# A change to a kernel

A Trainium2 kernel in raw Bass. Each change is traced through the code before it is run; then its result is given, and at the end why.

## The inputs

From the reference program:

~~~python
kernel_name = 'mk_perceiver_d1_seqx_r4_b1bd10'
~~~

The reference program's inputs, by name, type and shape:

~~~text
x: float32 [32, 64, 256]
ctx_1024: float32 [32, 1601, 256]
L0_xattn_ws_w: float32 [256, 4096]
L0_xattn_sa_wq: float32 [256, 256]
L0_xattn_sa_wk: float32 [256, 256]
L0_xattn_sa_wv: float32 [256, 256]
L0_xattn_qa_q: float32 [64, 256]
L0_xattn_qa_wk: float32 [256, 256]
L0_xattn_qa_wv: float32 [256, 256]
L0_xattn_mn_w: float32 [64, 256]
L0_xattn_hn_w: float32 [64, 256]
L0_attn_Wq: float32 [256, 256]
L0_attn_bq: float32 [256]
L0_attn_Wk1: float32 [256, 256]
L0_attn_bk1: float32 [256]
L0_attn_Wk2: float32 [256, 256]
L0_attn_bk2: float32 [256]
L0_attn_Wv1: float32 [256, 256]
L0_attn_bv1: float32 [256]
L0_attn_Wv2: float32 [256, 256]
L0_attn_bv2: float32 [256]
L0_attn_g1: float32 [16]
L0_attn_g2: float32 [16]
L0_attn_g3: float32 [16]
L0_attn_g4: float32 [16]
L0_attn_ln_g: float32 [256]
L0_attn_ln_b: float32 [256]
L0_attn_Wo: float32 [256, 256]
L0_attn_bo: float32 [256]
L0_ffn_router_weight: float32 [8, 256]
L0_ffn_router_bias: float32 [8]
L0_ffn_gate_up_proj: float32 [8, 1024, 256]
L0_ffn_gate_up_proj_bias: float32 [8, 1024]
L0_ffn_down_proj: float32 [8, 256, 512]
L0_ffn_down_proj_bias: float32 [8, 256]
~~~

## The kernel

This version passes the check below. Parts that the changes do not touch are left out, as marked.

~~~python
import concourse.bass as bass
from concourse import mybir
from contextlib import ExitStack
F32 = mybir.dt.float32
F32R = mybir.dt.float32r
ALU = mybir.AluOpType
ACT = mybir.ActivationFunctionType
AX = mybir.AxisListType
P = 128
B, S, D = 32, 64, 256
CTX = 1601
STRIDE, WIN = 8, 16
NWIN = (CTX + STRIDE - (CTX - WIN) % STRIDE - WIN) // STRIDE + 1
BF = STRIDE * D
NROW = 112
NREST = 96
NBLK = NROW + NREST
NT = 202
# ... lines 19 to 21 left out
CT = CF // P
FT = WIN * D // P
DK = D // P
# ... lines 25 to 27 left out
H = 16
HD = D // H
E = 8
ROWS = B * S
LN_EPS = 1e-5
RMS_EPS = 1.1920929e-07
def cross_attention(nc, io, rows, mean, rstd, ident):
    ctx = ExitStack()
    def sb(name, shape, dt=F32):
        return ctx.enter_context(nc.sbuf_tensor(name, shape, dt))
    def pb(name):
        return ctx.enter_context(nc.psum_tensor(name, [P, 512], F32))
    def sem(name):
        return ctx.enter_context(nc.semaphore(name))
    with ctx:
# ... lines 43 to 52 left out
        w_hi = [sb(f"w_hi{i}", [P, 2, CT, 2, S], F32R) for i in range(2)]
        w_lo = [sb(f"w_lo{i}", [P, 2, CT, 2, S], F32R) for i in range(2)]
# ... lines 55 to 71 left out
        stat = sb("stat", [P, 6])
        mv = sb("mv", [P, 2])
        std = sb("std", [P, 4])
        inv = sb("inv", [P, 3])
# ... lines 76 to 105 left out
        turned = sem("turned")
# ... lines 107 to 127 left out
        def _(sp):
# ... lines 129 to 170 left out
        def _(pool):
            tiles = [n_raw[0][NREST:NROW, 1, :, :], n_raw[1][NREST:NROW, 1, :, :], prob[:, :], ident[:, :]]
# ... lines 173 to 183 left out
        def need(eng, name, t, back=0):
            if not (isinstance(t, int) and t < back):
                eng.wait_ge(s[name], t + 1 - back)
        def row(t):
            return rows[:, bass.ds(t, 1), :].rearrange("p o d -> p (o d)")
        def fold_targets(side, i):
            if side == "g":
                j, = i
                at = slice(8 * (j % 2), 8 * (j % 2) + 8)
# ... lines 193 to 204 left out
        def _(act):
# ... lines 206 to 335 left out
        def _(dve):
# ... lines 337 to 342 left out
            def split_t(t, c):
                dve.wait_ge(t_hi_done, CH * t + (c + 1))
                dve.tensor_tensor(t_lo[c % 2][:, :, :], t_raw[c % 2][:, :, :], t_hi[c % 2][:, :, :].bitcast(F32),
                                  ALU.subtract).then_inc(t_lo_done, 1)
            def split_n(t, c, b):
                dve.wait_ge(n_hi_done, 2 * CH * t + (2 * c + b + 1))
                dve.tensor_tensor(n_lo[b][:, :, :], n_raw[c % 2][:, :, b, :], n_hi[b][:, :, :].bitcast(F32),
                                  ALU.subtract).then_inc(n_lo_done, 1)
            def copy_w(t, c, b):
                dve.wait_ge(w_hi_done, 2 * CH * t + (2 * c + b + 1))
                dve.tensor_tensor(w_lo[c % 2][:, :, :, b, :].rearrange("p h k q -> p k h q"),
                                  ps_v[b][:, :].rearrange("p (k h q) -> p k h q", k=CT, h=2),
                                  w_hi[c % 2][:, :, :, b, :].bitcast(F32).rearrange("p h k q -> p k h q"),
                                  ALU.subtract).then_inc(w_lo_done, 1)
            def softmax(t):
# ... lines 358 to 360 left out
                dve.tensor_tensor(score[0:S, :], ps_s[0:S, 0:NWIN], other[0:S, :], ALU.add).then_inc(added, 1)
                dve.tensor_tensor(score[S:P, :], ps_s[S:P, NT + 1:NT + 1 + NWIN], other[S:P, :],
                                  ALU.add).then_inc(added, 1)
# ... lines 364 to 366 left out
                dve.tensor_scalar(ntop[:, :], top[:, :], -SCALE, None, ALU.mult).then_inc(ntop_done, 1)
            def copy_pt(t):
                dve.wait_ge(exp_done, t + 1)
                dve.reciprocal(rden[:, bass.ds(t, 1)], den[:, :]).then_inc(rden_done, 1)
                dve.wait_ge(pt_hi_done, t + 1)
                dve.tensor_tensor(pt_lo[:, :, :, :, :].rearrange("p k b h q -> p (k b h q)"),
                                  ps_p[0:NROW, :],
                                  pt_hi[:, :, :, :, :].bitcast(F32).rearrange("p k b h q -> p (k b h q)"),
                                  ALU.subtract).then_inc(pt_lo_done, 1)
            def norm_a(t):
                dve.wait_ge(x_landed, 5 * 16)
                need(dve, "mu", t, back=1)
                dve.bn_stats(stat[:, :], row(t)).then_inc(s["st0"], 1)
                dve.wait_ge(x_landed, 5 * 16)
                need(dve, "st0", t)
                dve.bn_aggr(mv[:, :], stat[:, :]).then_inc(s["mv0"], 1)
            def norm_b(t):
                need(dve, "sd1", t)
                need(dve, "sd0", t)
                dve.reciprocal(inv[:, 0:2], std[:, 0:2]).then_inc(s["iv"], 1)
                need(dve, "iv", t)
                dve.tensor_scalar(hn[:, :], row(t), mv[:, 0:1], inv[:, 1:2], ALU.subtract, ALU.mult).then_inc(s["h"], 1)
# ... lines 389 to 391 left out
                dve.tensor_tensor(hn[:, :], hn[:, :], memw[:, :], ALU.add).then_inc(s["hs"], 1)
            def norm_c(t):
                need(dve, "sd2", t)
                dve.reciprocal(inv[:, 2:3], std[:, 2:3]).then_inc(s["iv2"], 1)
# ... lines 396 to 399 left out
                dve.tensor_tensor(row(t), row(t), memw[:, :], ALU.add).then_inc(s["x1"], 1)
                dve.wait_ge(x_landed, 5 * 16)
                need(dve, "x1", t)
                dve.bn_stats(stat[:, :], row(t)).then_inc(s["st1"], 1)
                dve.wait_ge(x_landed, 5 * 16)
                need(dve, "st1", t)
                dve.bn_aggr(mv[:, :], stat[:, :]).then_inc(s["mv1"], 1)
            def norm_d(t):
                need(dve, "mv1", t)
                dve.tensor_copy(mean[:, bass.ds(t, 1)], mv[:, 0:1]).then_inc(s["mu"], 1)
                need(dve, "sd3", t)
                dve.reciprocal(rstd[:, bass.ds(t, 1)], std[:, 3:4]).then_inc(s["rs"], 1)
# ... lines 412 to 453 left out
        def _(pe):
            pe.wait_ge(qa_landed, 48)
            for m in range(DK):
                for k in range(DK):
                    mm = pe.matmul(ps_a[:, m * S:(m + 1) * S], qa_wk[:, k, m * P:(m + 1) * P], qa_q[:, k, :],
                                   start=k == 0, stop=k == DK - 1)
            mm.then_inc(a1_ready, 1)
            pe.wait_ge(a1_copied, 1)
            for n, j, side, i in fold_banks():
# ... lines 463 to 466 left out
                tiles = range(8) if side == "g" else range(2 * i[1], 2 * i[1] + 2)
                rhs = a1 if side == "g" else qa_wv
                width = S if side == "g" else D
                for o, f in enumerate(tiles):
                    for k in range(DK):
                        mm = pe.matmul(ps_fold[n % 4][:, o * width:(o + 1) * width], ws[:, j % 2, k, f * P:(f + 1) * P],
                                       rhs[:, k, :], start=k == 0, stop=k == DK - 1)
                mm.then_inc(fold_ready, 1)
            def scores(t, c):
# ... lines 476 to 478 left out
                for k in range(CT):
                    ft = c * CT + k
                    prods = hi_lo_products(g_hi, g_lo, t_hi[c % 2], t_lo[c % 2])
                    for i, (a, b) in enumerate(prods):
                        mm = pe.matmul(ps_s[:, 0:2 * NT], a[:, ft, :, :], b[:, k, :],
                                       start=ft == 0 and i == 0, stop=ft == CH * CT - 1 and i == 2)
                mm.then_inc(scores_done, 1)
            def blocks(t, c, b):
# ... lines 487 to 492 left out
                for kt in range(2):
                    for x, y in hi_lo_products(pt_hi, pt_lo, n_hi[b], n_lo[b]):
                        mm = pe.matmul(ps_w[b][:, :], x[:, kt, b, :, :], y[:, kt, :], start=i == 0, stop=i == 5)
                        i += 1
                mm.then_inc(pw_done, 1)
            def turn(t, c, b):
                pe.wait_ge(pw_copied, 2 * CH * t + (2 * c + b + 1))
                if not (isinstance(t, int) and t == 0 and c == 0):
                    pe.wait_ge(w_lo_done, 2 * CH * t + (2 * c + b - 1))
                for ft in range(CT):
                    mm = pe.transpose(ps_v[b][:, ft * P:(ft + 1) * P], pw[b][:, ft * P:(ft + 1) * P], ident[:, :])
                mm.then_inc(turned, 1)
            def values(t, c, h):
# ... lines 506 to 509 left out
                for k in range(CT):
                    ft = h * CH * CT + c * CT + k
                    for i, (x, y) in enumerate(hi_lo_products(w_hi[c % 2], w_lo[c % 2], v_hi, v_lo)):
                        mm = pe.matmul(ps_m[:, 0:D], x[:, h, k, :, :], y[:, ft, :],
                                       start=c == 0 and h == 0 and k == 0 and i == 0,
                                       stop=c == CH - 1 and h == 1 and k == CT - 1 and i == 2)
                if h:
                    mm.then_inc(mem_done, 1)
            def transpose_prob(t):
# ... lines 519 to 521 left out
                for kt in range(2):
                    for h in range(2):
                        mm = pe.transpose(ps_p[0:NROW, :].rearrange("p (k b h q) -> p k b h q", k=2, b=2, h=2)
                                          [:, kt, :, h, :],
                                          prob[:, 1 - h + kt * NROW:1 - h + (kt + 1) * NROW], ident[:, :])
                mm.then_inc(pt_ready, 1)
# ... lines 528 to 532 left out
            def step(t, last):
                first = isinstance(t, int) and t == 0
                for c in range(CH):
# ... lines 536 to 545 left out
                    turn(t, c, 0)
# ... lines 547 to 550 left out
                    turn(t, c, 1)
# ... lines 552 to 559 left out
            with pe.Fori(1, PAIRS - 1) as t:
                step(t, False)
            step(PAIRS - 1, True)
            for h in range(2):
                values(PAIRS - 1, CH - 1, h)
            for i in range(2):
                norm_sum(PAIRS - 1, i)
def latent_attention(nc, io, rows, mean, rstd, ident, xt_hi, xt_lo, logits):
    ctx = ExitStack()
    def sb(name, shape, dt=F32):
        return ctx.enter_context(nc.sbuf_tensor("a_" + name, shape, dt))
    def two(name, shape, dt=F32):
        return [sb(f"{name}{i}", shape, dt) for i in range(2)]
    def pb(name):
        return ctx.enter_context(nc.psum_tensor("a_" + name, [P, 512], F32))
    def sem(name):
# ... lines 576 to 582 stand in the diff
        w_hi = sb("w_hi", [P, DK, 6 * D], F32R)
        w_lo = sb("w_lo", [P, DK, 6 * D], F32R)
        wr_raw = sb("wr_raw", [P, DK, E])
        wr_hi = sb("wr_hi", [P, DK, E], F32R)
        wr_lo = sb("wr_lo", [P, DK, E], F32R)
        NB = 5 * D + E
# ... lines 589 to 595 stand in the diff
        inv = sb("inv", [P, 1])
        fstat = sb("fstat", [P, 6])
# ... lines 598 to 626 stand in the diff
        bo_ready = sem("bo_ready")
# ... lines 628 to 669 stand in the diff
            def then(ins):
                n[0] += 1
# ... lines 672 to 684 stand in the diff
                                    pattern=[[-HD, P // HD], [0, HD]], channel_multiplier=1))
            then(pool.affine_select(out=view, in_=view, compare_op=ALU.is_ge, fill=0.0, base=HD - 1,
                                    pattern=[[HD, P // HD], [0, HD]], channel_multiplier=-1))
            assert n[0] == MADE
            def keep(t, p):
                need(pool, "xr_l", t)
                for src, dst in ((xr_hi, xt_hi), (xr_lo, xt_lo)):
                    pool.tensor_copy(dst[:, :, bass.ds(t * P, P)], src[:, :, :].bitcast(F32)).then_inc(s["xs"], 1)
            with pool.Fori(0, NTILE) as t:
                keep(t, 0)
# ... lines 695 to 761 stand in the diff
            dve.wait_ge(w_high, 1)
            dve.tensor_tensor(w_lo[:, :, :], w_raw[:, :, :], w_hi[:, :, :].bitcast(F32), ALU.subtract)\
               .then_inc(w_ready, 1)
            dve.wait_ge(w_high, 2)
            dve.tensor_tensor(wr_lo[:, :, :], wr_raw[:, :, :], wr_hi[:, :, :].bitcast(F32), ALU.subtract)\
               .then_inc(w_ready, 1)
            dve.wait_ge(w_high, 3)
            dve.tensor_tensor(bias_row[32:33, :], bias_raw[:, :], bias_row[0:1, :].bitcast(F32), ALU.subtract)\
# ... lines 770 to 866 stand in the diff
                for k in range(DK):
                    for a, b in hi_lo_products(*lhs, *rhs):
                        mm = pe.matmul(out, a(k), b(k), start=i == 0, stop=i == n - 1)
                        i += 1
                if bias is not None:
                    mm = pe.matmul(out, ones[:, :], bias, start=False, stop=True)
# ... lines 873 to 956 stand in the diff
TC = 512
NQ = ROWS // TC
NI = I // P
def experts(nc, io, rows, xt_hi, xt_lo, logits, ident, out):
    ctx = ExitStack()
    def sb(name, shape, dt=F32):
        return ctx.enter_context(nc.sbuf_tensor("e_" + name, shape, dt))
    def two(name, shape, dt=F32):
        return [sb(f"{name}{i}", shape, dt) for i in range(2)]
    def pb(name):
        return ctx.enter_context(nc.psum_tensor("e_" + name, [P, 512], F32))
    def sem(name):
        return ctx.enter_context(nc.semaphore("e_" + name))
    NTILE = ROWS // P
    TQ = TC // P
    SHIFTED = 2
    with ctx:
        gu_raw = sb("gu_raw", [P, DK, 2 * I])
        gu_hi = two("gu_hi", [P, DK, 2 * I], F32R)
        gu_lo = two("gu_lo", [P, DK, 2 * I], F32R)
        dn_raw = sb("dn_raw", [P, NI, D])
        dn_hi = two("dn_hi", [P, NI, D], F32R)
        dn_lo = two("dn_lo", [P, NI, D], F32R)
        gub = two("gub", [P, 2 * NI])
        dnb = sb("dnb", [E, D])
        gate = two("gate", [P, TC])
        up = two("up", [P, TC])
        sig = two("sig", [P, TC])
        prod = two("prod", [P, TC])
        a_hi = two("a_hi", [P, NI, TC], F32R)
        a_lo = two("a_lo", [P, NI, TC], F32R)
        beats = sb("beats", [P, NTILE, E])
        rank = sb("rank", [P, NTILE, E])
        best = sb("best", [P, NTILE])
        comb = sb("comb", [P, NTILE, E])
        total = sb("total", [P, NTILE])
        comb_t = two("comb_t", [E, 4 * P])
        ps_g = [pb("ps_g0"), pb("ps_g1")]
        ps_u = [pb("ps_u0"), pb("ps_u1")]
        ps_d = [pb("ps_d0"), pb("ps_d1")]
        ps_c = pb("ps_c")
        ps_b = pb("ps_b")
# ... lines 999 to 1017 left out
        def need(eng, name, t, back=0, per=1, i=None):
            if not (isinstance(t, int) and t < back):
                eng.wait_ge(s[name], per * t + (per if i is None else i + 1) - per * back)
        def schedule(eng, chunk, split=None):
# ... lines 1022 to 1038 left out
        def bias_there(eng, e, p):
            eng.wait_ge(gub_landed[p], 8 * e + (16 - 8 * p))
        @block.sync
        def _(sp):
# ... lines 1043 to 1060 left out
            for q in range(NQ):
                sp.wait_ge(s["y"], TQ * (NQ * (E - 1) + q + 1))
# ... lines 1063 to 1065 left out
        def _(act):
# ... lines 1067 to 1073 left out
            def high(e, q, it):
                need(act, "act", WS * e + NI * q + it)
                if it == 0:
                    need(act, "down", NQ * e + q, back=2, per=2)
                act.activation(a_hi[q % 2][:, it, :], prod[it % 2][:, :], ACT.Copy).then_inc(s["a_hi"], 1)
            def chunk(e, p, q):
# ... lines 1080 to 1082 left out
                for it in range(NI):
# ... lines 1084 to 1090 left out
                    act.activation(sig[v][:, :], gate[v][:, :], ACT.Sigmoid, scale=ALPHA).then_inc(s["sig"], 1)
# ... lines 1092 to 1095 left out
                if start:
                    for g in range(NTILE // 4):
# ... lines 1098 to 1100 left out
                        act.activation(comb_t[g % 2][:, :], ps_c[0:E, :], ACT.Copy).then_inc(ct_copied, 1)
            routed = [False]
# ... lines 1103 to 1111 left out
        def _(dve):
# ... lines 1113 to 1119 left out
            def route():
# ... lines 1121 to 1141 left out
                dve.tensor_tensor(comb[:, :, :], comb[:, :, :], over(total[:, :]), ALU.mult).then_inc(combined, 1)
            def low(e, q, it):
                need(dve, "a_hi", WS * e + (NI * q + it))
                dve.tensor_tensor(a_lo[q % 2][:, it, :], prod[it % 2][:, :], a_hi[q % 2][:, it, :].bitcast(F32),
                                  ALU.subtract).then_inc(s["a_lo"], 1)
            def activate(e, q, it):
# ... lines 1148 to 1156 left out
                dve.tensor_tensor(prod[v][:, :], prod[v][:, :], sig[v][:, :], ALU.mult).then_inc(s["act"], 1)
            def add(e, q, d):
                need(dve, "down", NQ * e + q, per=2, i=d)
                for i in range(2):
                    t = TQ * q + 2 * d + i
                    dve.scalar_tensor_tensor(rows[:, t, :], ps_d[d][:, i * D:(i + 1) * D], comb[:, t, bass.ds(e, 1)],
                                             rows[:, t, :], ALU.mult, ALU.add).then_inc(s["y"], 1)
            def chunk(e, p, q):
# ... lines 1165 to 1188 left out
                if start:
                    for g in range(NTILE // 2):
                        dve.wait_ge(bias_done, g + 1)
                        dve.tensor_tensor(rows[:, 2 * g:2 * g + 2, :], rows[:, 2 * g:2 * g + 2, :],
                                          ps_b[:, :].rearrange("p (t d) -> p t d", d=D), ALU.add).then_inc(biased, 1)
                    dve.wait_ge(biased, NTILE // 2)
                    dve.wait_ge(combined, 1)
            routed = [False]
# ... lines 1197 to 1209 left out
        def _(pe):
            def down(e, p, q, d):
# ... lines 1212 to 1216 left out
                for i in range(2):
                    r = slice((2 * d + i) * P, (2 * d + i + 1) * P)
                    for k in range(NI):
                        for n, (x, y) in enumerate(hi_lo_products(a_hi[q % 2], a_lo[q % 2], dn_hi[p], dn_lo[p])):
                            mm = pe.matmul(ps_d[d][:, i * D:(i + 1) * D], x[:, k, r], y[:, k, :],
                                           start=k == 0 and n == 0, stop=k == NI - 1 and n == 2)
                mm.then_inc(s["down"], 1)
            def chunk(e, p, q):
# ... lines 1225 to 1229 left out
                for it in range(NI):
                    w, v = WS * e + (NI * q + it), it % 2
                    for bank, made, free, o in ((ps_g, "gu_g", "gate", 0), (ps_u, "gu_u", "up", I)):
# ... lines 1233 to 1235 left out
                        for k in range(DK):
                            for x, y in hi_lo_products(gu_hi[p], gu_lo[p], xt_hi, xt_lo):
                                mm = pe.matmul(bank[v][:, :], x[:, k, c], y[:, k, r], start=i == 0, stop=i == 5)
                                i += 1
                        mm.then_inc(s[made], 1)
# ... lines 1241 to 1244 left out
            def biases():
                pe.wait_ge(combined, 1)
                pe.wait_ge(dnb_landed, 16)
                for g in range(NTILE // 4):
                    if g:
                        pe.wait_ge(ct_copied, g)
                    for t in range(4):
                        mm = pe.transpose(ps_c[0:E, t * P:(t + 1) * P], comb[:, 4 * g + t, :], ident[:, :])
                    mm.then_inc(ct_done, 1)
                    pe.wait_ge(ct_copied, g + 1)
                    for h in range(2):
                        if g or h:
                            pe.wait_ge(biased, 2 * g + h)
                        for t in range(2):
                            o = (2 * h + t) * P
                            mm = pe.matmul(ps_b[:, t * D:(t + 1) * D], comb_t[g % 2][:, o:o + P], dnb[:, :],
                                           start=True, stop=True)
                        mm.then_inc(bias_done, 1)
            schedule(pe, chunk)
            for d in range(2):
                down(E - 1, 1, NQ - 1, d)
def program(nc, io, out):
    NTILE = ROWS // P
    with ExitStack() as outer:
        def sb(name, shape, dt=F32):
            return outer.enter_context(nc.sbuf_tensor(name, shape, dt))
        ident = sb("ident", [P, P])
        rows = sb("rows", [P, NTILE, D])
        mean = sb("mean", [P, NTILE])
        rstd = sb("rstd", [P, NTILE])
        cross_attention(nc, io, rows, mean, rstd, ident)
        xt_hi = sb("xt_hi", [P, DK, ROWS], F32R)
        xt_lo = sb("xt_lo", [P, DK, ROWS], F32R)
        logits = sb("logits", [P, NTILE, E])
        latent_attention(nc, io, rows, mean, rstd, ident, xt_hi, xt_lo, logits)
        experts(nc, io, rows, xt_hi, xt_lo, logits, ident, out)
def lay_out(inputs):
    import numpy as np
    a = {k: np.asarray(v) for k, v in inputs.items()}
    xa, la, ff = "L0_xattn_", "L0_attn_", "L0_ffn_"
# ... lines 1285 to 1294 stand in the diff
    io |= {"gu": a[ff + "gate_up_proj"].transpose(0, 2, 1), "dn": a[ff + "down_proj"].transpose(0, 2, 1),
           "gub": a[ff + "gate_up_proj_bias"].reshape(E, 2 * I // P, P).transpose(0, 2, 1),
           "dnb": a[ff + "down_proj_bias"]}
    return {k: np.ascontiguousarray(v) for k, v in io.items()}
def kernel(**inputs):
    import concourse.bacc as bacc
    from concourse.bass_utils import run_bass_kernel_spmd
    arrays = lay_out(inputs)
    nc = bacc.Bacc("TRN2", target_bir_lowering=False, num_devices=1)
    io = {k: nc.dram_tensor(k, v.shape, F32, kind="ExternalInput").ap() for k, v in arrays.items()}
    out = nc.dram_tensor("out", (B, S, D), F32, kind="ExternalOutput").ap()
    program(nc, io, out)
    return run_bass_kernel_spmd(nc, [arrays], core_ids=[0]).results[0]["out"]
~~~

## The check

Each version is built for the chip and then run in the instruction-level simulator with its race detector on. The run must end, and the outputs must be finite and agree with the reference within bounds. A version can fail by a data race, a semaphore race, a deadlock, NaN or inf, wrong values, a read of memory that it has not written, or a refusal by the build. The simulator fills memory that was never written with NaN and refuses most reads of bytes that still belong to an earlier tile. The race detector takes semaphore waits and drains, with what follows from them, as order. Queue order serves between TensorE's matmuls and transposes, except in the row-tile case below; on another engine it does not order a compute instruction's write after an earlier compute instruction's read, whatever the distance. It also counts as data races, when nothing orders them, two engines on one PSUM bank and 32-partition quadrant, reads included; two matmuls from different row tiles of one tiling mode into one bank and quadrant; and two Pool instructions in which different Q7 cores both read or both write the same 16 partitions, the cores being counted from each operand's start partition. A wait on an engine's compute instruction covers its earlier compute instructions. Most reads of SBUF or PSUM bytes last written under another tensor's name are refused, padding included.

## Change 1, to the kernel above

~~~diff
--- before.py
+++ after.py
@@ -576,7 +576,7 @@
         return ctx.enter_context(nc.semaphore("a_" + name))
     with ctx:
         eps = sb("ln_eps", [P, 1])
-        ind = sb("ind", [P, 2], F32R)
+        mean_of = sb("mean_of", [P, P], F32R)
         mask = sb("mask", [P, P])
         ones = sb("ones", [P, P], F32R)
         w_raw = sb("w_raw", [P, DK, 6 * D])
@@ -589,7 +589,8 @@
         bias_raw = sb("bias_raw", [1, NB])
         bias_row = sb("bias_row", [P, NB], F32R)
         cols = sb("cols_sb", [P, 7, DK])
-        BQ, G1, G2, G3, G4, LG, LB = range(7)
+        BQ, G1, G3, G4, G2, LG, LB = range(7)
+        q_bias = sb("q_bias", [P, 3, DK])
         stat = sb("stat", [P, 6])
         mv = sb("mv", [P, 2])
         std = sb("std", [P, 1])
@@ -598,29 +599,27 @@
         fmv = sb("fmv", [P, 2])
         fstd = sb("fstd", [P, 1])
         finv = sb("finv", [P, 1])
-        xn = two("xn", [P, D])
-        xa_hi = two("xa_hi", [P, DK, P], F32R)
-        xa_lo = two("xa_lo", [P, DK, P], F32R)
+        xn = sb("xn", [P, D])
+        xa_hi = sb("xa_hi", [P, DK, P], F32R)
+        xa_lo = sb("xa_lo", [P, DK, P], F32R)
         kv_hi = two("kv_hi", [P, 4, D], F32R)
         kv_lo = two("kv_lo", [P, 4, D], F32R)
-        q1 = two("q1_", [P, 2, DK, S + 2])
-        sm = two("sm", [P, 2, 3, DK, P])
-        av = two("av", [P, 2, DK, 2])
-        c2 = two("c2_", [P, 2, DK])
-        mixed = two("mixed", [P, DK, 2, S])
-        on = two("on", [P, D])
+        qv = two("qv", [P, 3, DK, P])
+        sq = sb("sq", [P, 2, DK * P])
+        mx = sb("mx", [P, 2, 3, DK * P])
+        on = sb("on", [P, D])
         ot_hi = sb("ot_hi", [P, DK, P], F32R)
         ot_lo = sb("ot_lo", [P, DK, P], F32R)
-        xf = two("xf", [P, D])
+        xf = sb("xf", [P, D])
         xr_hi = sb("xr_hi", [P, DK, P], F32R)
         xr_lo = sb("xr_lo", [P, DK, P], F32R)
-        ps_t = pb("ps_t")
+        ps_x = pb("ps_x")
         ps_kv = [pb("ps_kv0"), pb("ps_kv1")]
-        ps_q = pb("ps_q")
+        ps_qw = pb("ps_qw")
         ps_sq = pb("ps_sq")
+        ps_vm = pb("ps_vm")
         ps_o = pb("ps_o")
         ps_d = pb("ps_d")
-        ps_e = pb("ps_e")
         landed = sem("w_landed")
         made = sem("made")
         gained = sem("gained")
@@ -628,42 +627,42 @@
         w_high = sem("w_high")
         w_ready = sem("w_ready")
         s = {n: sem(n) for n in (
-            "xn xt xa_h xa_l kv_done kv_h kv_l q_done qc sq sm s12 vm av o c2 m0 m1 m2 tr st mv sd iv on ot ot_h "
+            "xn xt xa_h xa_l kv0 kv1 kv_h kv_l q_done qc sq sm s12 av o st mv sd iv on ot ot_h "
             "ot_l wo x2 fst fmv fsd fiv xf xft xr_h xr_l xs lg lgc").split()}
         block = ctx.enter_context(nc.Block())
         NTILE = ROWS // P
         def need(eng, name, t, back=0, per=1, i=None):
-            if not (isinstance(t, int) and t < back):
-                eng.wait_ge(s[name], per * t + (per if i is None else i + 1) - per * back)
+            if isinstance(t, int):
+                if t < back:
+                    return
+                t = min(t - back, NTILE - 1) + back
+            eng.wait_ge(s[name], per * t + (per if i is None else i + 1) - per * back)
         def ticks(eng, stages):
-            deepest = max(lag for lag, _ in stages)
-            start = LOOPED
             def tick(n, slot, among):
                 for lag, f in stages:
                     if among(lag):
                         f(n - lag, (slot + lag) % 2)
-            for n in range(start):
+            for n in range(DEEPEST):
                 tick(n, n % 2, lambda lag: n >= lag)
-            with eng.Fori(start // 2, NTILE // 2) as i:
+            with eng.Fori(DEEPEST // 2, NTILE // 2) as i:
                 for j in range(2):
                     tick(2 * i + j, j, lambda lag: True)
-            for n in range(NTILE, NTILE + deepest):
+            for n in range(NTILE, NTILE + DEEPEST):
                 tick(n, n % 2, lambda lag: n - lag < NTILE)
-        LOOPED = 8
-        def o_of(ct, k):
-            return ps_o[:, (3 * ct + k) * (S + 2):(3 * ct + k + 1) * (S + 2)]
+        DEEPEST = 4
         def row(t):
             return rows[:, bass.ds(t, 1), :].rearrange("p o d -> p (o d)")
         @block.sync
         def _(sp):
-            for i, w in enumerate(("k1", "v1", "k2", "v2", "q", "o")):
+            for i, w in enumerate(("k2", "v2", "k1", "v1", "q", "o")):
                 sp.dma_start(w_raw[:, :, i * D:(i + 1) * D], io["W" + w].rearrange("(k p) h -> p k h", p=P))\
                   .then_inc(landed, 16)
             sp.dma_start(bias_raw[:, :], io["bias"]).then_inc(landed, 16)
             sp.dma_start(wr_raw[:, :, :], io["router_w"].rearrange("(k p) e -> p k e", p=P)).then_inc(landed, 16)
             sp.dma_start(cols[:, :, :], io["cols"]).then_inc(landed, 16)
         LANDED = 9 * 16
-        MADE = 11
+        GAINED = 17
+        MADE = 7
         @block.gpsimd
         def _(pool):
             n = [0]
@@ -672,13 +671,9 @@
                 ins.then_inc(made, 1)
                 pool.wait_ge(made, n[0])
             then(pool.memset(eps[:, :], LN_EPS))
-            then(pool.memset(ind[:, :].bitcast(F32), 0.0))
-            then(pool.memset(ind[0:S, 0:1].bitcast(F32), 1.0 / S))
-            then(pool.memset(ind[S:P, 1:2].bitcast(F32), 1.0 / S))
+            then(pool.memset(mean_of[:, :].bitcast(F32), 1.0 / S))
             then(pool.memset(ones[:, :].bitcast(F32), 1.0))
             then(pool.memset(bias_row[:, :].bitcast(F32), 0.0))
-            for i in range(2):
-                then(pool.memset(q1[i][:, :, :, S:S + 2], 1.0))
             then(pool.memset(mask[:, :], 1.0 / S))
             view = mask[:, :].rearrange("p (j i) -> p j i", i=HD)
             then(pool.affine_select(out=view, in_=view, compare_op=ALU.is_ge, fill=0.0, base=0,
@@ -695,67 +690,67 @@
         @block.scalar
         def _(act):
             act.wait_ge(made, MADE)
-            act.wait_ge(gained, 13)
+            act.wait_ge(gained, GAINED)
             act.activation(w_hi[:, :, :], w_raw[:, :, :], ACT.Copy).then_inc(w_high, 1)
             act.activation(wr_hi[:, :, :], wr_raw[:, :, :], ACT.Copy).then_inc(w_high, 1)
             act.activation(bias_row[0:1, :], bias_raw[:, :], ACT.Copy).then_inc(w_high, 1)
             def high(dst, src, name):
                 act.activation(dst, src, ACT.Copy).then_inc(s[name], 1)
+            def routed(t, p):
+                need(act, "xft", t)
+                need(act, "xt", t, back=-3)
+                need(act, "lg", t, back=1)
+                need(act, "xs", t, back=1, per=2)
+                high(xr_hi[:, :, :], ps_x[:, D:].rearrange("p (k r) -> p k r", k=DK), "xr_h")
             def transposed(t, p):
                 need(act, "xt", t)
-                need(act, "q_done", t, back=2)
-                high(xa_hi[p][:, :, :], ps_t[:, 0:D].rearrange("p (k r) -> p k r", k=DK), "xa_h")
-            def projected(t, p):
-                for i in range(2):
-                    need(act, "kv_done", t, per=2, i=i)
-                    if i == 0:
-                        need(act, "vm", t, back=2)
-                    high(kv_hi[p][:, 2 * i:2 * i + 2, :], ps_kv[i][:, :].rearrange("p (j d) -> p j d", d=D), "kv_h")
-                need(act, "q_done", t)
-                need(act, "o", t, back=2, per=2)
-                for ct in range(DK):
-                    act.activation(q1[p][:, :, ct, 0:S], ps_q[:, ct * P:(ct + 1) * P].rearrange("p (b r) -> p b r", b=2),
-                                   ACT.Identity, bias=cols[:, BQ, ct:ct + 1]).then_inc(s["qc"], 1)
-            def mix(t, p):
-                for b in range(2):
-                    need(act, "c2", t, per=2, i=b)
-                    if b == 0:
-                        need(act, "tr", t, back=2)
-                    for ct in range(DK):
-                        act.activation(mixed[p][:, ct, b, :], o_of(ct, 2)[:, 0:S], ACT.Identity,
-                                       scale=cols[:, G4, ct:ct + 1], bias=c2[p][:, b, ct:ct + 1]).then_inc(s["m0"], 1)
+                need(act, "q_done", t, back=1)
+                high(xa_hi[:, :, :], ps_x[:, 0:D].rearrange("p (k r) -> p k r", k=DK), "xa_h")
             def norm_mixed(t, p):
                 need(act, "mv", t)
                 need(act, "iv", t, back=1)
                 act.activation(std[:, :], mv[:, 1:2], ACT.Sqrt, bias=eps[:, :]).then_inc(s["sd"], 1)
+            def projected(i):
+                def f(t, p):
+                    need(act, f"kv{i}", t)
+                    need(act, "sq", t, back=2, per=2)
+                    high(kv_hi[p][:, 2 * i:2 * i + 2, :], ps_kv[i][:, :].rearrange("p (j d) -> p j d", d=D), "kv_h")
+                return f
             def turned(t, p):
                 need(act, "ot", t)
                 need(act, "wo", t, back=1)
                 high(ot_hi[:, :, :], ps_d[:, 0:D].rearrange("p (k r) -> p k r", k=DK), "ot_h")
+            def queries(t, p):
+                need(act, "q_done", t)
+                need(act, "o", t, back=2)
+                need(act, "x2", t, back=2)
+                for k, g in enumerate((G1, G3, G4)):
+                    for ct in range(DK):
+                        act.activation(qv[p][:, k, ct, :], ps_qw[:, ct * P:(ct + 1) * P], ACT.Identity,
+                                       scale=cols[:, g, ct:ct + 1], bias=q_bias[:, k, ct:ct + 1])\
+                           .then_inc(s["qc"], 1)
             def norm_out(t, p):
                 need(act, "fmv", t)
                 need(act, "fiv", t, back=1)
                 act.activation(fstd[:, :], fmv[:, 1:2], ACT.Sqrt, bias=eps[:, :]).then_inc(s["fsd"], 1)
-            def routed(t, p):
-                need(act, "xft", t)
-                need(act, "lg", t, back=1)
-                need(act, "xs", t, back=1, per=2)
-                high(xr_hi[:, :, :], ps_e[:, 0:D].rearrange("p (k r) -> p k r", k=DK), "xr_h")
-            ticks(act, [(1, transposed), (7, routed), (6, turned), (4, mix), (2, projected), (6, norm_out),
-                        (5, norm_mixed)])
+            ticks(act, [(4, routed), (1, transposed), (3, norm_mixed), (1, projected(0)), (3, turned),
+                        (1, projected(1)), (1, queries), (3, norm_out)])
         @block.vector
         def _(dve):
             def wide(x, shape):
                 return x.to_broadcast(shape)
             dve.wait_ge(landed, LANDED)
-            n = 0
             for j in range(5):
                 for k in range(DK):
                     at = w_raw[:, k, j * D + k * P:j * D + (k + 1) * P]
                     dve.tensor_tensor(at, at, ident[:, :], ALU.add).then_inc(gained, 1)
+            for k, g in enumerate((G1, G3, G4)):
+                dve.tensor_tensor(q_bias[:, k, :], cols[:, g, :], cols[:, BQ, :], ALU.mult).then_inc(gained, 1)
+            dve.wait_ge(gained, 13)
+            dve.tensor_tensor(q_bias[:, 2, :], q_bias[:, 2, :], cols[:, G2, :], ALU.add).then_inc(gained, 1)
             dve.wait_ge(bo_ready, 1)
             bo = bias_raw[0:1, 4 * D:5 * D]
-            dve.tensor_tensor(bo, bo, ps_e[0:1, 0:D], ALU.add).then_inc(gained, 1)
+            dve.tensor_tensor(bo, bo, ps_o[0:1, 0:D], ALU.add).then_inc(gained, 1)
             for k in range(DK):
                 at = w_raw[:, k, 5 * D:6 * D]
                 dve.tensor_scalar(at, at, cols[:, LG, k:k + 1], None, ALU.mult).then_inc(gained, 1)
@@ -770,97 +765,87 @@
                .then_inc(w_ready, 1)
             def low(dst, src, hi, name):
                 dve.tensor_tensor(dst, src, hi.bitcast(F32), ALU.subtract).then_inc(s[name], 1)
-            def norm(t, p):
-                need(dve, "xt", t, back=2)
-                dve.tensor_scalar(xn[p][:, :], row(t), mean[:, bass.ds(t, 1)], rstd[:, bass.ds(t, 1)], ALU.subtract,
-                                  ALU.mult).then_inc(s["xn"], 1)
+            def stats(src, st, out, done_st, done, t):
+                dve.wait_ge(landed, LANDED)
+                dve.bn_stats(st[:, :], src).then_inc(s[done_st], 1)
+                dve.wait_ge(landed, LANDED)
+                need(dve, done_st, t)
+                dve.bn_aggr(out[:, :], st[:, :]).then_inc(s[done], 1)
+            def stats_mixed(t, p):
+                need(dve, "o", t)
+                stats(ps_o[:, 0:D], stat, mv, "st", "mv", t)
+            def routed(t, p):
+                need(dve, "xr_h", t)
+                need(dve, "xa_h", t, back=-3)
+                low(xr_lo[:, :, :], ps_x[:, D:].rearrange("p (k r) -> p k r", k=DK), xr_hi[:, :, :], "xr_l")
             def transposed(t, p):
                 need(dve, "xa_h", t)
-                low(xa_lo[p][:, :, :], ps_t[:, 0:D].rearrange("p (k r) -> p k r", k=DK), xa_hi[p][:, :, :], "xa_l")
-            def projected(t, p):
-                for i in range(2):
-                    need(dve, "kv_h", t, per=2, i=i)
-                    low(kv_lo[p][:, 2 * i:2 * i + 2, :], ps_kv[i][:, :].rearrange("p (j d) -> p j d", d=D),
-                        kv_hi[p][:, 2 * i:2 * i + 2, :], "kv_l")
-            def squares(t, p):
-                need(dve, "o", t, back=2, per=2)
-                for b in range(2):
+                low(xa_lo[:, :, :], ps_x[:, 0:D].rearrange("p (k r) -> p k r", k=DK), xa_hi[:, :, :], "xa_l")
+            def norm_mixed(t, p):
+                need(dve, "sd", t)
+                dve.reciprocal(inv[:, :], std[:, :]).then_inc(s["iv"], 1)
+                need(dve, "iv", t)
+                need(dve, "ot", t, back=1)
+                dve.tensor_scalar(on[:, :], ps_o[:, 0:D], mv[:, 0:1], inv[:, :], ALU.subtract, ALU.mult)\
+                   .then_inc(s["on"], 1)
+            def squares(b):
+                def f(t, p):
                     need(dve, "sq", t, per=2, i=b)
-                    dve.tensor_tensor(sm[p][:, b, 0:2, :, :].rearrange("p w c d -> p (w c) d"),
+                    need(dve, "o", t, back=1)
+                    dve.tensor_tensor(sq[:, :, :].rearrange("p w (c d) -> p (w c) d", d=P),
                                       ps_sq[:, :].rearrange("p (w d) -> p w d", d=P),
                                       wide(mask[:, :].rearrange("p (o d) -> p o d", o=1), [P, 4, P]), ALU.mult)\
                        .then_inc(s["sm"], 1)
                     need(dve, "sm", t, per=2, i=b)
-                    dve.tensor_tensor(sm[p][:, b, 2, :, :], sm[p][:, b, 0, :, :], sm[p][:, b, 1, :, :], ALU.mult)\
-                       .then_inc(s["s12"], 1)
-                need(dve, "vm", t)
-                for w, g in enumerate((G3, G1)):
-                    dve.tensor_tensor(av[p][:, w, :, :],
-                                      ps_q[:, D + 4 * w:D + 4 * w + 4].rearrange("p (c b) -> p c b", b=2),
-                                      wide(cols[:, g, :].rearrange("p (c o) -> p c o", o=1), [P, DK, 2]), ALU.mult)\
-                       .then_inc(s["av"], 1)
-            def mix(t, p):
-                for b in range(2):
-                    need(dve, "o", t, per=2, i=b)
-                    dve.tensor_tensor(c2[p][:, b, :],
-                                      ps_o[:, 0:6 * (S + 2)].rearrange("p (c k r) -> p c k r", c=DK, k=3)[:, :, 2, S],
-                                      cols[:, G2, :], ALU.mult).then_inc(s["c2"], 1)
-                    for k, w, got, done in ((0, 1, "m0", "m1"), (1, 0, "m1", "m2")):
-                        for ct in range(DK):
-                            need(dve, got, t, per=4, i=2 * b + (1 if k == 0 else ct))
-                            dve.scalar_tensor_tensor(mixed[p][:, ct, b, :], o_of(ct, k)[:, 0:S],
-                                                     av[p][:, w, ct, b:b + 1], mixed[p][:, ct, b, :], ALU.mult,
-                                                     ALU.add).then_inc(s[done], 1)
-            def stats(t, src, st, out, done_st, done):
-                dve.bn_stats(st[:, :], src).then_inc(s[done_st], 1)
-                dve.wait_ge(landed, LANDED)
-                need(dve, done_st, t)
-                dve.bn_aggr(out[:, :], st[:, :]).then_inc(s[done], 1)
-            def norm_mixed(t, p):
-                dve.wait_ge(landed, LANDED)
-                need(dve, "tr", t)
-                stats(t, ps_d[:, 0:D], stat, mv, "st", "mv")
-                need(dve, "sd", t)
-                dve.reciprocal(inv[:, :], std[:, :]).then_inc(s["iv"], 1)
-                need(dve, "iv", t)
-                need(dve, "ot", t, back=2)
-                dve.tensor_scalar(on[p][:, :], ps_d[:, 0:D], mv[:, 0:1], inv[:, :], ALU.subtract, ALU.mult)\
-                   .then_inc(s["on"], 1)
+                    dve.tensor_tensor(mx[:, b, 2, :], sq[:, 0, :], sq[:, 1, :], ALU.mult).then_inc(s["s12"], 1)
+                    dve.tensor_tensor(mx[:, b, 0:2, :], ps_vm[:, :].rearrange("p (w d) -> p w d", w=2), sq[:, :, :],
+                                      ALU.mult).then_inc(s["av"], 1)
+                return f
+            def projected(i):
+                def f(t, p):
+                    need(dve, "kv_h", t, per=2, i=i)
+                    low(kv_lo[p][:, 2 * i:2 * i + 2, :], ps_kv[i][:, :].rearrange("p (j d) -> p j d", d=D),
+                        kv_hi[p][:, 2 * i:2 * i + 2, :], "kv_l")
+                return f
+            def logit(t, p):
+                need(dve, "lg", t)
+                need(dve, "ot_h", t, back=-1)
+                dve.tensor_copy(logits[:, bass.ds(t, 1), :].rearrange("p o e -> p (o e)"), ps_d[:, D:D + E])\
+                   .then_inc(s["lgc"], 1)
             def turned(t, p):
                 need(dve, "ot_h", t)
                 low(ot_lo[:, :, :], ps_d[:, 0:D].rearrange("p (k r) -> p k r", k=DK), ot_hi[:, :, :], "ot_l")
+            def norm(t, p):
+                need(dve, "xt", t, back=1)
+                dve.tensor_scalar(xn[:, :], row(t), mean[:, bass.ds(t, 1)], rstd[:, bass.ds(t, 1)], ALU.subtract,
+                                  ALU.mult).then_inc(s["xn"], 1)
             def norm_out(t, p):
                 need(dve, "wo", t)
-                dve.tensor_tensor(row(t), row(t), ps_e[:, 0:D], ALU.add).then_inc(s["x2"], 1)
+                need(dve, "q_done", t, back=-2)
+                dve.tensor_tensor(row(t), row(t), ps_qw[:, D:], ALU.add).then_inc(s["x2"], 1)
                 dve.wait_ge(landed, LANDED)
                 need(dve, "x2", t)
-                stats(t, row(t), fstat, fmv, "fst", "fmv")
+                stats(row(t), fstat, fmv, "fst", "fmv", t)
                 need(dve, "fsd", t)
                 dve.reciprocal(finv[:, :], fstd[:, :]).then_inc(s["fiv"], 1)
                 need(dve, "fiv", t)
-                need(dve, "xft", t, back=2)
-                dve.tensor_scalar(xf[p][:, :], row(t), fmv[:, 0:1], finv[:, :], ALU.subtract, ALU.mult)\
+                need(dve, "xft", t, back=1)
+                dve.tensor_scalar(xf[:, :], row(t), fmv[:, 0:1], finv[:, :], ALU.subtract, ALU.mult)\
                    .then_inc(s["xf"], 1)
-            def routed(t, p):
-                need(dve, "xr_h", t)
-                low(xr_lo[:, :, :], ps_e[:, 0:D].rearrange("p (k r) -> p k r", k=DK), xr_hi[:, :, :], "xr_l")
-            def logit(t, p):
-                need(dve, "lg", t)
-                dve.tensor_copy(logits[:, bass.ds(t, 1), :].rearrange("p o e -> p (o e)"), ps_e[:, D:D + E])\
-                   .then_inc(s["lgc"], 1)
-            ticks(dve, [(1, transposed), (7, routed), (6, turned), (4, mix), (2, projected), (7, logit), (3, squares),
-                        (6, norm_out), (5, norm_mixed), (0, norm)])
+            ticks(dve, [(3, stats_mixed), (4, routed), (1, transposed), (3, norm_mixed), (2, squares(0)),
+                        (1, projected(0)), (4, logit), (3, turned), (2, squares(1)), (1, projected(1)), (0, norm),
+                        (3, norm_out)])
         @block.tensor
         def _(pe):
             pe.wait_ge(landed, LANDED)
             for k in range(DK):
-                mm = pe.matmul(ps_e[0:1, 0:D], cols[:, LB, k:k + 1], w_raw[:, k, 5 * D:6 * D], start=k == 0,
+                mm = pe.matmul(ps_o[0:1, 0:D], cols[:, LB, k:k + 1], w_raw[:, k, 5 * D:6 * D], start=k == 0,
                                stop=k == DK - 1)
             mm.then_inc(bo_ready, 1)
             pe.wait_ge(w_ready, 3)
             def turn(bank, src, name):
                 for k in range(DK):
-                    mm = pe.transpose(bank[:, k * P:(k + 1) * P], src(k), ident[:, :])
+                    mm = pe.transpose(bank[:, k * P:(k + 1) * P], src[:, k * P:(k + 1) * P], ident[:, :])
                 mm.then_inc(s[name], 1)
             def product(out, lhs, rhs, bias=None):
                 i, n = 0, 3 * DK + (bias is not None)
@@ -873,84 +858,85 @@
                 return mm
             def tiles(x):
                 return lambda k: x[:, k, :]
+            xa = (tiles(xa_hi), tiles(xa_lo))
+            def weights(at):
+                return [lambda k, w=w: w[:, k, at] for w in (w_hi, w_lo)]
+            def routed(t, p):
+                need(pe, "xf", t)
+                need(pe, "xr_l", t, back=1)
+                need(pe, "xa_l", t, back=-2)
+                turn(ps_x[:, D:], xf, "xft")
             def transposed(t, p):
                 need(pe, "xn", t)
+                need(pe, "xr_l", t, back=4)
                 need(pe, "xa_l", t, back=1)
-                turn(ps_t, lambda k: xn[p][:, k * P:(k + 1) * P], "xt")
-            def projected(t, p):
-                need(pe, "xa_l", t)
-                need(pe, "kv_l", t, back=1, per=2)
-                x = (tiles(xa_hi[p]), tiles(xa_lo[p]))
-                for i in range(2):
-                    at = slice(2 * i * D, 2 * (i + 1) * D)
-                    product(ps_kv[i][:, :], x, [lambda k, w=w: w[:, k, at] for w in (w_hi, w_lo)],
-                            bias_row[:, at]).then_inc(s["kv_done"], 1)
-                need(pe, "qc", t, back=1, per=2)
-                need(pe, "av", t, back=2, per=2)
-                for ct in range(DK):
-                    at = slice(4 * D + ct * P, 4 * D + (ct + 1) * P)
-                    mm = product(ps_q[:, ct * P:(ct + 1) * P], [lambda k, w=w: w[:, k, at] for w in (w_hi, w_lo)], x)
-                mm.then_inc(s["q_done"], 1)
-            def squares(t, p):
-                need(pe, "kv_l", t, per=2)
-                for b in range(2):
+                turn(ps_x[:, 0:D], xn, "xt")
+            def squares(b):
+                def f(t, p):
+                    need(pe, "kv_l", t, per=2)
                     if b:
-                        need(pe, "sm", t, per=2, i=0)
+                        need(pe, "av", t, per=2, i=0)
                     else:
-                        need(pe, "sm", t, back=1, per=2)
+                        need(pe, "av", t, back=1, per=2)
                     r = slice(b * S, (b + 1) * S)
                     for j in range(2):
                         for ct in range(DK):
                             c = slice(ct * P, (ct + 1) * P)
+                            o = (2 * j + ct) * P
                             for i, (x, y) in enumerate(hi_lo_products(kv_hi[p], kv_lo[p], kv_hi[p], kv_lo[p])):
-                                o = (2 * j + ct) * P
-                                mm = pe.matmul(ps_sq[:, o:o + P], x[r, 2 * j, c], y[r, 2 * j + 1, c], start=i == 0,
-                                               stop=i == 2)
+                                mm = pe.matmul(ps_sq[:, o:o + P], x[r, 2 - 2 * j, c], y[r, 3 - 2 * j, c],
+                                               start=i == 0, stop=i == 2)
+                    for i, x in enumerate((kv_hi[p], kv_lo[p])):
+                        mm = pe.matmul(ps_vm[:, :], mean_of[r, :],
+                                       x[r, :, :].rearrange("r (w o) d -> r w o d", o=2)[:, :, 1, :],
+                                       start=i == 0, stop=i == 1)
                     mm.then_inc(s["sq"], 1)
-                need(pe, "qc", min(t + 1, NTILE - 1) if isinstance(t, int) else t + 1, per=2)
-                for w in range(2):
-                    for ct in range(DK):
-                        o = D + 4 * w + 2 * ct
-                        for i, x in enumerate((kv_hi[p], kv_lo[p])):
-                            mm = pe.matmul(ps_q[:, o:o + 2], x[:, 2 * w + 1, ct * P:(ct + 1) * P], ind[:, :],
-                                           start=i == 0, stop=i == 1)
-                mm.then_inc(s["vm"], 1)
-            def mix(t, p):
-                need(pe, "s12", t, per=2)
-                need(pe, "qc", t, per=2)
-                for b in range(2):
-                    if b:
-                        need(pe, "m2", t, per=4, i=1)
-                    else:
-                        need(pe, "m2", t, back=1, per=4)
-                    for ct in range(DK):
-                        for k in range(3):
-                            mm = pe.matmul(o_of(ct, k), sm[p][:, b, k, ct, :], q1[p][:, b, ct, :], start=True,
-                                           stop=True)
-                    mm.then_inc(s["o"], 1)
-            def norm_mixed(t, p):
-                need(pe, "m2", t, per=4)
-                need(pe, "ot_l", t, back=1)
-                turn(ps_d, lambda k: mixed[p][:, k, :, :].rearrange("p b r -> p (b r)"), "tr")
+                return f
+            def projected(i):
+                def f(t, p):
+                    need(pe, "xa_l", t)
+                    need(pe, "kv_l", t, back=1, per=2, i=i)
+                    at = slice(2 * i * D, 2 * (i + 1) * D)
+                    product(ps_kv[i][:, :], xa, weights(at), bias_row[:, at]).then_inc(s[f"kv{i}"], 1)
+                return f
+            def logit(t, p):
+                need(pe, "xr_l", t)
+                need(pe, "lgc", t, back=1)
+                need(pe, "ot_l", t)
+                product(ps_d[:, D:D + E], (tiles(xr_hi), tiles(xr_lo)), (tiles(wr_hi), tiles(wr_lo)),
+                        bias_row[:, 5 * D:]).then_inc(s["lg"], 1)
             def turned(t, p):
                 need(pe, "on", t)
-                turn(ps_d, lambda k: on[p][:, k * P:(k + 1) * P], "ot")
+                need(pe, "ot_l", t, back=1)
+                need(pe, "lgc", t, back=2)
+                turn(ps_d[:, 0:D], on, "ot")
             def output(t, p):
                 need(pe, "ot_l", t)
-                need(pe, "lgc", t, back=1)
-                at = slice(5 * D, 6 * D)
-                product(ps_e[:, 0:D], (tiles(ot_hi), tiles(ot_lo)),
-                        [lambda k, w=w: w[:, k, at] for w in (w_hi, w_lo)],
+                need(pe, "x2", t, back=1)
+                need(pe, "qc", t, back=-1, per=6)
+                product(ps_qw[:, D:], (tiles(ot_hi), tiles(ot_lo)), weights(slice(5 * D, 6 * D)),
                         bias_row[:, 4 * D:5 * D]).then_inc(s["wo"], 1)
-            def routed(t, p):
-                need(pe, "xf", t)
-                turn(ps_e, lambda k: xf[p][:, k * P:(k + 1) * P], "xft")
-            def logit(t, p):
-                need(pe, "xr_l", t)
-                product(ps_e[:, D:D + E], (tiles(xr_hi), tiles(xr_lo)), (tiles(wr_hi), tiles(wr_lo)),
-                        bias_row[:, 5 * D:]).then_inc(s["lg"], 1)
-            ticks(pe, [(1, transposed), (7, routed), (6, turned), (4, mix), (2, projected), (7, logit), (6, output),
-                       (3, squares), (5, norm_mixed)])
+            def queries(t, p):
+                need(pe, "qc", t, back=1, per=6)
+                need(pe, "x2", t, back=3)
+                for ct in range(DK):
+                    mm = product(ps_qw[:, ct * P:(ct + 1) * P], weights(slice(4 * D + ct * P, 4 * D + (ct + 1) * P)),
+                                 xa)
+                mm.then_inc(s["q_done"], 1)
+            def mix(t, p):
+                need(pe, "av", t, per=2)
+                need(pe, "qc", t, per=6)
+                need(pe, "on", t, back=1)
+                for b in range(2):
+                    r = slice(b * S, (b + 1) * S)
+                    for ct in range(DK):
+                        c = slice(ct * P, (ct + 1) * P)
+                        for k in range(3):
+                            mm = pe.matmul(ps_o[r, c], qv[p][:, k, ct, r], mx[:, b, k, c], start=k == 0,
+                                           stop=k == 2)
+                mm.then_inc(s["o"], 1)
+            ticks(pe, [(4, routed), (1, transposed), (2, squares(0)), (1, projected(0)), (4, logit), (3, turned),
+                       (2, squares(1)), (1, projected(1)), (3, output), (1, queries), (2, mix)])
 I = 512
 TOP = 4
 ALPHA, LIMIT = 1.702, 7.0
@@ -1285,10 +1271,10 @@
     ctx = np.zeros((B, NBLK, BF), np.float32)
     ctx.reshape(B, NBLK * STRIDE, D)[:, :CTX] = a["ctx_1024"]
     t = ctx[:, :NT].reshape(PAIRS, 2, NT, CH, CT, P).transpose(0, 3, 5, 4, 1, 2).reshape(PAIRS, CH, P, CT, 2 * NT)
-    col = [a[la + "bq"]] + [np.repeat(a[la + f"g{i}"], HD) for i in range(1, 5)] + [a[la + "ln_g"], a[la + "ln_b"]]
+    col = [a[la + "bq"]] + [np.repeat(a[la + f"g{i}"], HD) for i in (1, 3, 4, 2)] + [a[la + "ln_g"], a[la + "ln_b"]]
     io = {"x": a["x"], "ctxN": ctx, "ctxT": t, "qa_qT": a[xa + "qa_q"].T, "qa_wk": a[xa + "qa_wk"],
           "qa_wvT": a[xa + "qa_wv"].T, "ws_w": a[xa + "ws_w"], "mn_w": a[xa + "mn_w"], "hn_w": a[xa + "hn_w"],
-          "bias": np.concatenate([a[la + n] for n in ("bk1", "bv1", "bk2", "bv2", "bo")]
+          "bias": np.concatenate([a[la + n] for n in ("bk2", "bv2", "bk1", "bv1", "bo")]
                                  + [a[ff + "router_bias"]])[None],
           "cols": np.stack(col).reshape(7, DK, P).transpose(2, 0, 1), "router_w": a[ff + "router_weight"].T}
     io |= {"W" + n: a[la + "W" + n].T for n in ("q", "k1", "v1", "k2", "v2", "o")}
~~~

### Trace

1. Hunks, in order.
- Buffers: `ind` becomes `mean_of` [P,P]; `cols` is re-indexed; `q_bias` is added; `xn`, `xa_*`, `on`, `xf` become single; `q1`, `sm`, `av`, `c2`, `mixed` give way to `qv` (two), `sq`, `mx`.
- PSUM: `ps_x`, two `ps_kv`, `ps_qw`, `ps_sq`, `ps_vm`, `ps_o`, `ps_d`.
- Semaphores: `kv0`/`kv1` replace `kv_done`; `vm c2 m0 m1 m2 tr` go.
- `need` clips integer t; `ticks` has `DEEPEST` = 4.
- Sync: weight order k2, v2, k1, v1. Pool: fewer memsets.
- ACT, DVE and PE stages are rewritten. `lay_out` reorders gains and biases.

2. Counts. Pool makes eps, mean_of, ones, bias_row, mask and two selects: 7 = `MADE`. `gained`: 10 + 3 + 1 + 1 + 2 = 17 = `GAINED`. `dve.wait_ge(gained, 13)` follows the three `q_bias` products, so the G2 add reads finished bytes. Banks: 8. SBUF shrinks.

3. Is the algebra kept? kv holds k2, v2, k1, v1. With j=0, `x[r, 2 - 2 * j, c]` is k1 and `y[r, 3 - 2 * j, c]` is v1, so `sq[:,0]` is s1 and `sq[:,1]` is s2. `ps_vm` takes odd slots: v2 mean, then v1 mean. Hence mx[0] = s1·v2, mx[1] = s2·v1, mx[2] = s1·s2, paired with G1, G3, G4. The old code paired s1 with G1·v2 and s2 with G3·v1: the same. G is constant per head and the mask is head-diagonal, so scaling q's rows equals scaling output columns. The old G2 term was a column sum of s12; adding G2 to `q_bias[:,2]` gives it. `lay_out` uses (1, 3, 4, 2), matching `BQ, G1, G3, G4, G2`, and bk2, bv2, bk1, bv1 match the weights.

4. Shapes. `ps_o[r, c]` takes lhsT `qv[p][:, k, ct, r]` [128,64] and rhs [128,128], giving [64,128] at partition 0 or 64, already row-major, so `tr` can go. `ps_vm[:, :]` takes moving 2×256 = 512 columns: one bank. Stationary and moving both start at 0 or 64. Each DVE op has at most one PSUM input.

5. Row tiles: `squares(0)` uses rows 0–63 and `squares(1)` rows 64–127, into the same `ps_sq` and `ps_vm`. Can they overlap? `need(pe, "av", t, per=2, i=0)` comes before b=1, and `need(pe, "av", t, back=1, per=2)` before b=0. `av` follows `sq`, so the earlier matmuls are complete. No overlap exists.

6. `sq` is a single buffer on DVE. Does anything order the sm write of b=1 after the b=0 reads, given that queue order does not? DVE waits `sq` i=1, which PE posts only after `av` i=0; that covers s12 too. For b=0 of t+1 the chain is `av`(t). `mx` is guarded by `need(dve, "o", t, back=1)`.

7. `ps_x` at tick n: PE writes xft(n-4), then xt(n-1). Before xft it waits `xa_l` with back=-2, which is xa_l(n-2), and xr_l(n-5). ACT routed waits `xt` back=-3, which is xt(n-1), so both PE writes are done. DVE routed waits `xa_h` back=-3, so both ACT reads are done. Middle trip n=10: xft(6), xt(9), xr_h(6), xa_h(9), xr_l(6), xa_l(9); next, xft(7) waits xa_l(9). Tail n=17: routed(13) asks for xt(16), clipped to 15, already posted. In ticks 1–3, `need(pe, "xa_l", t, back=1)` does the work alone.

8. `ps_qw` at tick n: PE writes wo(n-3), then q(n-1). wo waits x2(n-4) and `qc` back=-1, value 6(t+2), which is all of qc(n-2). DVE x2(n-3) waits `q_done` back=-2, which is q_done(n-1). ACT queries(n-1) waits `x2` back=2, which is x2(n-3). Thus PE, DVE, ACT, then PE. Last trip n=18: output(15) asks for qc(16), clipped to 15; norm_out(15) asks for q_done(17), clipped to 15.

9. `ps_d`: lg(n-4) waits lgc(n-5) and ot_l(n-4); ot(n-3) waits `on` and lgc(n-5). ACT ot_h(n-3) waits ot, so lg is also written. DVE lgc waits `ot_h` back=-1, then ot_l. No two engines meet. At n=19 the clip gives ot_h(15).

10. `ps_o`: mix(t) waits on(t-1), the last DVE reader. The start-up `ps_o[0:1, 0:D]` product is read by DVE before any `av`, and mix(0) waits `av`. The b halves sit in different quadrants, and each ct group finishes before the next start.

11. Same-engine reuse of statistics. bn_stats(t) overwrites `stat`, read by bn_aggr(t-1): `need(dve, "o", t)` follows on(t-1), which follows bn_aggr; `mv` and `inv` close the same way. For `fstat`, `fmv` and `finv` the wait on x2(t) covers every earlier DVE instruction.

12. Singles and rings. `xn`: xt(t-1). `xa_hi`: q_done(t-1), posted after both projections on PE. `on`: ot(t-1). `xf`: xft(t-1). `kv_hi[p]`: sq(t-2), posted on the vm matmul, the last reader. `qv[p]`: o(t-2). `xr_hi`: lg and xs of t-1. Each write waits for its readers.

13. Can the three engines block in one tick? PE routed needs xf(n-4) from the previous tick. DVE stats needs o(n-3), previous tick. ACT routed and transposed follow PE's two transposes; DVE norm_mixed then gives `on`; sq0 gives av. PE passes proj0 and logit, then turned; ACT turned follows kv_h0; DVE logit waits that ot_h, later than DVE sq0 and proj0, so PE `squares(1)` already has its av. ACT queries waits x2, which DVE posts before asking for fsd; ACT norm_out comes after. No cycle forms.

14. Loop start n=4 with symbolic t: turned t=1 lgc back=2 gives 0; transposed t=3 xr_l back=4 gives 0; queries t=3 x2 back=3 gives 1, posted in tick 3. No value is negative. Slot parity holds, since n is even at j=0.

15. Weighing: no fault stands. The riskiest access is DVE's read of `ps_qw[:, D:]` between PE and ACT on one bank; `need(dve, "q_done", t, back=-2)` with ACT's `need(act, "x2", t, back=2)` closes it. The forecast is a pass, with residual risk in a bank conflict overlooked among the shared halves.

Verdict before the run: it passes the check (chance of passing: 85 in 100).

### Result

The version passed the check.

## Why change 1 passed

A near version failed with a data race:

~~~text
PsumBankConflict: PSUM bank conflict (core 0): Activation READ(a_ps_qw) and the earlier DVE READ(a_ps_qw) both use PSUM bank 3, partitions 0-31, and nothing orders them: the earlier instruction is DVE instruction #696 and engine Activation is only synchronized with DVE instructions through #690.
Prior Instruction I-2631 : DVE TensorTensor wait:S[a_q_done]>=3 out=[dt.float32@rows_set:[[4096, 128], [1, 256]]] in=[dt.float32@rows_set:[[4096, 128], [1, 256]], dt.float32@a_ps_qw_set+256:[[512, 128], [1, 256]]] op=AluOpType.add  update:S[a_x2]++1
[cut]
~~~

From that version to this one:

~~~diff
--- before.py
+++ after.py
@@ -724,4 +724,5 @@
                 need(act, "q_done", t)
                 need(act, "o", t, back=2)
+                need(act, "x2", t, back=2)
                 for k, g in enumerate((G1, G3, G4)):
                     for ct in range(DK):
@@ -776,4 +777,5 @@
             def routed(t, p):
                 need(dve, "xr_h", t)
+                need(dve, "xa_h", t, back=-3)
                 low(xr_lo[:, :, :], ps_x[:, D:].rearrange("p (k r) -> p k r", k=DK), xr_hi[:, :, :], "xr_l")
             def transposed(t, p):
@@ -808,5 +810,5 @@
             def logit(t, p):
                 need(dve, "lg", t)
-                need(dve, "ot", t, back=-1)
+                need(dve, "ot_h", t, back=-1)
                 dve.tensor_copy(logits[:, bass.ds(t, 1), :].rearrange("p o e -> p (o e)"), ps_d[:, D:D + E])\
                    .then_inc(s["lgc"], 1)
~~~

It could most easily have broken in `ps_qw`, one bank shared by q (columns 0–255, read by ACT) and wo (columns 256–511, read by DVE). The rule is stated by the PSUM page, the check and the message alike: two engines on one bank and 32-partition quadrant need an order, reads included. The PSUM page adds that disjoint columns of the bank collide too.

In tick n, DVE's x2(n-3) read waits `need(dve, "q_done", t, back=-2)`, which is q_done(n-1). ACT's queries(n-1) wait for that same q_done. Without another wait, one PE increment releases both readers.

The near version shows this. Its DVE instruction waits `S[a_q_done]>=3`, so it is norm_out(0) in tick 3, and the ACT reader is likely queries(2) of that tick. ACT was synchronized only through DVE #690, while the read is #696. The added `need(act, "x2", t, back=2)` gives x2>=1 at t=2 and puts ACT after that read. PE then closes the ring: `need(pe, "qc", t, back=-1, per=6)` holds wo(n-3) until qc(n-2) is complete.

queries(0) and queries(1) skip the x2 wait, but the first x2 read waits q_done(2), which PE posts only after qc(1). The other two changed waits (one added, one moved from `ot` to `ot_h`) guard other banks; this message does not test them.

The trace in hindsight. The forecast was right. Step 8 decided it: it set out PE, DVE, ACT, PE on `ps_qw` with the x2(n-3) wait, and step 15 named that same wait as the closing line. Recounted, qc's 6(t+2) at t=n-3 is 6(n-1), all of qc(n-2), and queries at t=3 with `back=3` asks for x2>=1, posted in tick 3. The pass settles, in the simulator, the doubt left over the shared halves of `ps_x`, `ps_qw` and `ps_d`, and the cycle check of step 13. `GAINED` = 17 in step 2 can be recounted in full, since every line of `latent_attention` is printed here or in the diff. Behaviour on a chip was not run.

To carry over. When a change packs two results with different reader engines into one PSUM bank, check that the readers are ordered against each other, not just each behind the writer; one increment that releases both leaves their reads to collide.
